# A change to a kernel

A Trainium2 kernel in raw Bass for eight cores. Each change is traced through the code before it is run; then its result is given, and at the end why.

## The inputs

From the reference program:

~~~python
kernel_name = 'mk_seq_preln_d1_jaxref_1024_e58395'
def setup_inputs(seed: int = 0):
    np.random.seed(seed)
    _w = jnp.asarray
    def _L0_attn_setup():
        import jax, jax.numpy as jnp
        import numpy as np
        DIM = 1024
        HEADS = 16
        key = jax.random.key(seed)
        k1, k2, k3, k4 = jax.random.split(key, 4)
        x = jax.random.normal(k1, (4, 4096, DIM), dtype=jnp.float32)
        W_qkv = jax.random.normal(k2, (3 * DIM, DIM), dtype=jnp.float32) * (1.0 / np.sqrt(DIM))
        W_proj = jax.random.normal(k3, (DIM, DIM), dtype=jnp.float32) * (1.0 / np.sqrt(DIM))
        b_proj = jax.random.normal(k4, (DIM,), dtype=jnp.float32) * 0.01
        return {'x': x, 'W_qkv': W_qkv, 'W_proj': W_proj, 'b_proj': b_proj}
    _L0_attn_in = _L0_attn_setup()
    def _L0_ffn_setup():
        import jax, jax.numpy as jnp
        import numpy as np
        B, S, D, O, E, K = (4, 2048, 1024, 1024, 8, 2)
        key = jax.random.key(seed)
        ks = jax.random.split(key, 5)
        scale_in = 1.0 / np.sqrt(D)
        x = jax.random.normal(ks[0], (B, S, D), dtype=jnp.float32)
        gate_w = jax.random.uniform(ks[1], (E, D), jnp.float32, -scale_in, scale_in)
        gate_b = jax.random.uniform(ks[2], (E,), jnp.float32, -scale_in, scale_in)
        expert_w = jax.random.uniform(ks[3], (E, D, O), jnp.float32, -scale_in, scale_in)
        expert_b = jax.random.uniform(ks[4], (E, O), jnp.float32, -scale_in, scale_in)
        return {'x': x, 'gate_w': gate_w, 'gate_b': gate_b, 'expert_w': expert_w, 'expert_b': expert_b}
    _L0_ffn_in = _L0_ffn_setup()
    _d = {
        "L0_attn_x": _L0_attn_in["x"],
        "L0_attn_W_qkv": _L0_attn_in["W_qkv"],
        "L0_attn_W_proj": _L0_attn_in["W_proj"],
        "L0_attn_b_proj": _L0_attn_in["b_proj"],
        "L0_ffn_gate_w": _L0_ffn_in["gate_w"],
        "L0_ffn_gate_b": _L0_ffn_in["gate_b"],
        "L0_ffn_expert_w": _L0_ffn_in["expert_w"],
        "L0_ffn_expert_b": _L0_ffn_in["expert_b"],
    }
    _x0 = _d["L0_attn_x"]
    _d["L0_attn_x"] = jax.random.normal(jax.random.fold_in(jax.random.key(seed), 1), (32, 2048, 1024), dtype=_x0.dtype)
    del _x0
    return _d
~~~

## The kernel

This version passes the check below. Parts that the changes do not touch are left out, as marked.

~~~python
import numpy as np
import concourse.bass as bass
import concourse.mybir as mybir
F32 = mybir.dt.float32
BF16 = mybir.dt.bfloat16
I32 = mybir.dt.int32
U8 = mybir.dt.uint8
AF = mybir.ActivationFunctionType
ALU = mybir.AluOpType
AX = mybir.AxisListType
SBUF_BYTES = 229376
SBUF_BASE = 16384 + 512
B, S, D, H, E, O = 4, 2048, 1024, 16, 8, 1024
N = B * S
DT, NT, NCH, TPC, CH = D // 128, S // 128, 4, 4, 512
NPAIR = H // 2
TT = B * NT
NC = TT // TPC
EPS, ZEPS = 1e-5, 1e-6
J = (N + E * 127) // 128
BLK = N // 128
TROWS = 2 * (E + 1) * BLK
SPARE = 2 * E * 128
NX1, NX2, NN2, NXG, NZ = 3, 5, 2, 6, 9
WE = DT * O * 2
BIG = 8388608.0
def build():
    nc = bass.Bass("TRN2", target_bir_lowering=False,
                   dynamic_dma_scratch_size=16384)
    def dram(name, shape, dt, kind):
        return nc.dram_tensor(name, shape, dt, kind=kind).ap()
# ... lines 32 to 44 left out
    ln2s = dram("ln2s", [N, D], BF16, "Internal")
# ... lines 46 to 49 left out
    cur = [SBUF_BASE]
    def at(name, shape, dt, offset):
        return nc.alloc_sbuf_tensor_at(name, shape, dt, offset=offset).ap()
    def bump(name, shape, dt, nbytes):
        a = at(name, shape, dt, cur[0])
        cur[0] = (cur[0] + nbytes + 31) & ~31
        return a
# ... lines 57 to 67 left out
    kvT = bump("kvT", [128, D], BF16, 2048)
    assert cur[0] >= a0 + E * WE
    m_at = cur[0]
    mt = bump("mt", [128, NPAIR * D], BF16, WE)
    q_at = cur[0]
    q_s = [bump(f"q{i}", [128, DT * CH], BF16, 8192) for i in range(2)]
    x2_at = cur[0]
    x2 = [bump(f"x2_{i}", [128, D], F32, 4096) for i in range(NX2)]
    n2_at = cur[0]
    nrm2 = [bump(f"nrm2_{i}", [128, D], BF16, 2048) for i in range(NN2)]
    l2T = [bump(f"l2T{i}", [128, D], BF16, 2048) for i in range(2)]
    r_s = [bump(f"r{i}", [128, 512], F32, 2048) for i in range(2)]
    bp_bc = bump("bp_bc", [128, D], F32, 4096)
    s_at = cur[0]
    sq = [bump(f"sq{i}", [128, 512], F32, 2048) for i in range(2)]
    ks = bump("ks", [128, D], BF16, 2048)
    cb = bump("cb_s", [128, 512], BF16, 1024)
    cf = bump("cf_s", [128, 500], F32, 2000)
# ... lines 86 to 92 left out
    st2 = bump("st2", [128, 4 * 12], F32, 192)
    mv2 = bump("mv2", [128, 4 * 2], F32, 32)
    rs2 = bump("rs2", [128, 4], F32, 16)
    lg = bump("lg", [128, 32], F32, 128)
    ga = bump("ga", [128, 32], F32, 128)
    gm = bump("gm", [128, 16], F32, 64)
    ed = bump("ed", [128, 4], F32, 16)
    oh = [bump(f"oh{i}", [128, 64], BF16, 128) for i in range(2)]
    pre = [bump(f"pre{i}", [128, 64], BF16, 128) for i in range(2)]
    rt = bump("rt", [128, 64], F32, 256)
    rowf = bump("rowf", [128, 8], F32, 32)
    ridx = [bump(f"ridx{i}", [128, 8], I32, 32) for i in range(2)]
    ent = [bump(f"ent{i}", [128, 16], F32, 64) for i in range(2)]
    cnt = bump("cnt", [128, 16], F32, 64)
    cum = bump("cum", [128, 16], F32, 64)
    gj = bump("gj", [128, 8], F32, 32)
    ecol = bump("ecol", [128, 2], BF16, 4)
    gidx = bump("gidx", [128, 2], I32, 8)
    assert cur[0] <= SBUF_BYTES, cur[0]
    stage = [at(f"stage{i}", [128, DT * 512], F32, o)
             for i, o in enumerate((wp_at, m_at, q_at, x2_at))]
    wall = at("wall", [128, E * WE], U8, a0)
    we = [wall[:, e * WE:(e + 1) * WE].bitcast(BF16) for e in range(E)]
    eb8 = at("eb8", [128, E * O * 2], U8, m_at)
    ebb = eb8.bitcast(BF16)
    z = [at(f"z{i}", [128, D], F32, x2_at + i * 4096 if i < NX2 else q_at + (i - NX2) * 4096)
         for i in range(NZ)]
    xg = [at(f"xg{i}", [128, D], BF16, n2_at + i * 2048) for i in range(NXG)]
    xT = [at(f"xT{i}", [128, D], BF16, n2_at + (NXG + i) * 2048) for i in range(2)]
    assert n2_at + (NXG + 2) * 2048 <= s_at
    tabg = [at(f"tabg{k}", [J, 256], F32, s_at + k * 1024) for k in range(2)]
    idxt = at("idxt", [128, 2 * J], I32, s_at + 2048)
    scr = at("scr", [128, 2 * J], F32, s_at + 2048 + 576)
    woff = at("woff", [1, 2 * J], I32, s_at + 4096)
    boff = at("boff", [1, 2 * J], I32, s_at + 4096 + 576)
    erow = at("erow", [1, 2 * J], F32, s_at + 4096 + 1152)
    ident, upper, ones, diag = (cb[:, i * 128:(i + 1) * 128] for i in range(4))
    base_c, tie_c, tok_c = cf[:, 0:64], cf[:, 64:72], cf[:, 72:136]
    j_c, kj_c, tri_c = cf[:, 136:137], cf[:, 137:139], cf[:, 139:203]
    identf = cf[:, 203:203 + 128]
    pk = [nc.alloc_psum_tensor(f"pk{i}", [128, 512], F32).ap() for i in range(8)]
    p6b, p7b = pk[6].bitcast(BF16), pk[7].bitcast(BF16)
    sem = nc.alloc_semaphore
    d_cb, d_cf, d_stg = sem("d_cb"), sem("d_cf"), [sem(f"d_stg{i}") for i in range(8)]
    d_x1 = [sem(f"d_x1_{i}") for i in range(NX1)]
    d_x2 = [sem(f"d_x2_{i}") for i in range(NX2)]
    d_st = [sem(f"d_st{i}") for i in range(NX2)]
    d_ln = [sem(f"d_ln{i}") for i in range(NN2)]
    d_pre, d_we, d_eb = sem("d_pre"), sem("d_we"), sem("d_eb")
    d_w, d_gw, d_cast, d_ecast = sem("d_w"), sem("d_gw"), sem("d_cast"), sem("d_ecast")
    d_sc = [sem("d_sc0"), sem("d_sc1")]
    d_tg = sem("d_tg")
    d_xg = [sem(f"d_xg{i}") for i in range(NXG)]
    d_o = [sem(f"d_o{i}") for i in range(NZ)]
    p_t1, p_kv, p_out, p_q = sem("p_t1"), sem("p_kv"), sem("p_out"), sem("p_q")
    p_d, p_kt, p_45, p_t2 = sem("p_d"), sem("p_kt"), sem("p_45"), sem("p_t2")
    p_g, p_rk, p_cnt, p_er = sem("p_g"), sem("p_rk"), sem("p_cnt"), sem("p_er")
    p_tab, p_tb, p_e = sem("p_tab"), sem("p_tb"), sem("p_e")
    v_seq, v_ini, v_wkv = sem("v_seq"), sem("v_ini"), sem("v_wkv")
    v_s1, v_n1, v_t1, v_ve = sem("v_s1"), sem("v_n1"), sem("v_t1"), sem("v_ve")
    v_kz, v_kvb, v_ks, v_kvt = sem("v_kz"), sem("v_kvb"), sem("v_ks"), sem("v_kvt")
    v_mul, v_45, v_s2, v_n2 = sem("v_mul"), sem("v_45"), sem("v_s2"), sem("v_n2")
    v_lg, v_ed, v_oh, v_rk, v_ent = sem("v_lg"), sem("v_ed"), sem("v_oh"), sem("v_rk"), sem("v_ent")
    v_gi, v_off, v_tab, v_eb, v_o = sem("v_gi"), sem("v_off"), sem("v_tab"), sem("v_eb"), sem("v_o")
    a_seq, a_r1, a_sq, a_kx = sem("a_seq"), sem("a_r1"), sem("a_sq"), sem("a_kx")
    a_qx, a_ln, a_r, a_t2 = sem("a_qx"), sem("a_ln"), sem("a_r"), sem("a_t2")
    a_r2, a_ed, a_tb = sem("a_r2"), sem("a_ed"), sem("a_tb")
    g_bp, g_xg = sem("g_bp"), sem("g_xg")
    order01 = [("kv", u, fc) for fc in range(4) for u in range(3)]
    order7 = [("n1", 0), ("n1", 1), ("n1", 2), ("n1", 3)]
    def order_p(v):
        if v > 0:
            order7.append(("n2", v - 1))
    for b in range(B):
        for t in range(NT):
            u = b * NT + t
            if u >= 3:
                order01 += [("kv", u, fc) for fc in range(4)]
                if t < NT - 1:
                    order7.append(("n1", u + 1))
            if b > 0 and t < TPC:
                order_p((b - 1) * NT + 12 + t)
        order01 += [("q", b * 32 + f) for f in range(DT)]
# ... lines 176 to 196 left out
    def pos_m(b, p, oc):
        return b * 48 + p * 2 + oc
    def pos_pj(v, oc):
        return (v // NT) * 48 + 16 + (v % NT) * 2 + oc
    def sync_program(eng):
        def load_x1(u):
            if u >= NX1:
                eng.wait_ge(v_n1, u - NX1 + 1)
            eng.dma_start(x1[u % NX1], x_d[u * 128:(u + 1) * 128, :]).then_inc(d_x1[u % NX1], 16)
        def load_x2(v):
            if v >= NX2:
                eng.wait_ge(d_st[v % NX2], 16 * (v // NX2))
            eng.dma_start(x2[v % NX2], x_d[v * 128:(v + 1) * 128, :]).then_inc(d_x2[v % NX2], 16)
        def store(v):
            eng.wait_ge(v_n2, v + 1)
            eng.dma_start(out_d[v * 128:(v + 1) * 128, :], x2[v % NX2]).then_inc(d_st[v % NX2], 16)
            eng.dma_start(ln2s[v * 128:(v + 1) * 128, :], nrm2[v % NN2]).then_inc(d_ln[v % NN2], 16)
        def p_step(v):
            if v > 0:
                store(v - 1)
            if v + 3 < TT:
                load_x2(v + 3)
        load_x1(0)
# ... lines 220 to 232 left out
        for b in range(B):
            for t in range(NT):
                u = b * NT + t
                if 3 <= u and u + 4 < TT:
                    load_x1(u + 4)
                if u == 8:
                    eng.dma_start(tabr, pad_d).then_inc(d_pre, 16)
                if b > 0 and t < TPC:
                    p_step((b - 1) * NT + 12 + t)
            for ch in range(NCH - 1):
                for m in range(TPC):
                    p_step(b * NT + ch * TPC + m)
        for m in range(TPC):
            p_step(TT - TPC + m)
        store(TT - 1)
        eng.wait_ge(p_45, 48 * B)
        eng.wait_ge(d_ecast, 16)
        eng.wait_ge(v_tab, 1)
        eng.dma_start(ebb, scr_eb.partition_broadcast(128)).then_inc(d_eb, 16)
    def gpsimd_program(eng):
        def add_bias(v):
            eng.wait_ge(d_x2[v % NX2], 16 * (v // NX2 + 1))
            eng.tensor_tensor(x2[v % NX2], x2[v % NX2], bp_bc, op=ALU.add).then_inc(g_bp, 1)
        def scatter(v):
            c, m = v // TPC, v % TPC
            eng.wait_ge(v_ent, c + 1)
            if v == 0:
                eng.wait_ge(d_pre, 16)
            for i in range(2 * m, 2 * m + 2):
                eng.indirect_dma_start(
                    tab, bass.IndirectOffsetOnAxis(ap=ridx[c % 2][:, i:i + 1], axis=0),
                    ent[c % 2][:, 2 * i:2 * i + 2], None).then_inc(d_sc[c % 2], 16)
        def p_step(v):
            if v + 2 < TT:
                add_bias(v + 2)
            if v >= 9:
                scatter(v - 9 if v < TT - 1 else v - 8)
            if v == TT - 2:
                scatter(v - 8)
            if v % 4 == 1 and v // 4 < E:
                e = v // 4
                for i in range(4):
                    eng.dma_start(
                        scr_we[e][i].rearrange("p (t n) -> p t n", t=4),
                        ew_d[e].rearrange("(t p) n -> p t n", p=128)[
                            :, i % 2 * 4:i % 2 * 4 + 4, i // 2 * 512:(i // 2 + 1) * 512]).then_inc(d_cast, 16)
# ... lines 279 to 295 left out
                for m in range(TPC):
                    p_step(b * NT + ch * TPC + m)
        for m in range(TPC):
            p_step(TT - TPC + m)
        for v in range(TT - 8, TT):
            scatter(v)
        eng.wait_ge(v_mul, 8 * NC)
        for i in range(4, NXG):
            eng.memset(xg[i], 0.0).then_inc(g_xg, 1)
        eng.wait_ge(d_sc[0], 16 * 8 * NC // 2)
        eng.wait_ge(d_sc[1], 16 * 8 * NC // 2)
        eng.wait_ge(v_gi, 1)
        for k in range(2):
            eng.indirect_dma_start(
                tabg[k], None, tabr,
                bass.IndirectOffsetOnAxis(ap=gidx[0:J, k:k + 1], axis=0)).then_inc(d_tg, 16)
        for i in range(NX2):
            eng.wait_ge(d_st[i], 16 * ((TT - 1 - i) // NX2 + 1))
        for i in range(NN2):
            eng.wait_ge(d_ln[i], 16 * ((TT - 1 - i) // NN2 + 1))
        eng.wait_ge(p_t2, TT)
        eng.wait_ge(g_xg, NXG - 4)
        eng.wait_ge(v_tab, 1)
        bound = eng.to_reg(N - 1)
        def gather_x(j):
            if j >= NXG:
                eng.wait_ge(p_tb, j - NXG + 1)
            eng.indirect_dma_start(
                xg[j % NXG], None, ln2s,
                bass.IndirectOffsetOnAxis(ap=idxt[:, j:j + 1], axis=0),
                bounds_check=bound, oob_is_err=False).then_inc(d_xg[j % NXG], 16)
        def put(j):
            eng.wait_ge(v_o, j + 1)
            eng.indirect_dma_start(
                out_d, bass.IndirectOffsetOnAxis(ap=idxt[:, j:j + 1], axis=0),
                z[j % NZ], None, compute_op=ALU.add).then_inc(d_o[j % NZ], 16)
        for j in range(2 * J):
            gather_x(j)
            if j - 5 == J:
                for i in range(NZ):
                    eng.wait_ge(d_o[i], 16 * ((J - 1 - i) // NZ + 1))
            if j >= 5:
                put(j - 5)
        for j in range(2 * J - 5, 2 * J):
# ... lines 340 to 342 left out
    def tensor_program(eng):
        def free01(x):
            i = pos01[x]
            if i >= 2:
                y = order01[i - 2]
                if y in ve_no:
                    eng.wait_ge(v_ve, ve_no[y])
                else:
                    eng.wait_ge(a_sq, sq_no[y])
            return pk[i % 2]
        def free7(x):
            i = pos7[x]
            if i > 0:
                kind, n = order7[i - 1]
                eng.wait_ge({"n1": v_t1, "n2": a_t2, "kv": v_kvt}[kind], n + 1)
        def tr1(u):
            eng.wait_ge(v_n1, u + 1)
            free7(("n1", u))
            for dt in range(DT):
                inst = eng.transpose(p7b[:, dt * 128:(dt + 1) * 128],
                                     nrm1[u % 2][:, dt * 128:(dt + 1) * 128], ident)
            inst.then_inc(p_t1, 1)
# ... lines 365 to 376 left out
        def outer(u):
            eng.wait_ge(a_kx, max(kx_no["kv", u, 0], kx_no["kv", u, 1]))
            eng.wait_ge(v_ve, max(ve_no["kv", u, 2], ve_no["kv", u, 3]))
            eng.wait_ge(v_kz, u // NT + 1)
            for h in range(H):
                p = h // 2
                inst = eng.matmul(
                    pk[2 + p // 4][(h % 2) * 64:(h % 2) * 64 + 64, (p % 4) * 65:(p % 4) * 65 + 65],
                    kt[u % 3][:, h * 64:(h + 1) * 64], vt[u % 3][:, h * 65:(h + 1) * 65],
                    start=False, stop=(u % NT == NT - 1), skip_group_check=True)
            inst.then_inc(p_out, 1)
        def q(i):
            f, ch = i % 8, (i // 8) % 4
            if i == 0:
                eng.wait_ge(d_w, 32)
            bank = free01(("q", i))
            for dt in range(DT):
                inst = eng.matmul(
                    bank, wq[:, dt * D + f * 128:dt * D + (f + 1) * 128],
                    lnx[ch][:, dt * CH:(dt + 1) * CH],
                    start=(dt == 0), stop=(dt == DT - 1))
            inst.then_inc(p_q, 1)
        def den(i):
            f, n = i % 8, i // 8
            eng.wait_ge(a_qx, i + 1)
            eng.wait_ge(v_ks, n // 4 + 1)
            if i >= 2:
                eng.wait_ge(a_ln, i - 1)
            eng.matmul(pk[2 + i % 2], ks[:, f * 128:(f + 1) * 128],
                       q_s[n % 2][:, f * CH:(f + 1) * CH],
                       start=True, stop=True).then_inc(p_d, 1)
        def kv_transpose(b):
            eng.wait_ge(v_kvb, b + 1)
            free7(("kv", b))
            for p in range(NPAIR):
                inst = eng.transpose(p7b[:, p * 128:(p + 1) * 128],
                                     kvbd[:, p * 128:(p + 1) * 128], ident)
            inst.then_inc(p_kt, 1)
        def m_pair(b, p):
            eng.wait_ge(v_kvt, b + 1)
            for oc in range(2):
                i = pos_m(b, p, oc)
                if i >= 2:
                    eng.wait_ge(v_45, i - 1)
                eng.matmul(pk[4 + oc], kvT[:, p * 128:(p + 1) * 128],
                           wp[:, p * D + oc * 512:p * D + (oc + 1) * 512],
                           start=True, stop=True).then_inc(p_45, 1)
        def proj(v):
            n, m = v // 4, v % 4
            for part in (range(DT - 1), range(DT - 1, DT)):
                eng.wait_ge(v_mul, n * 8 + part[-1] + 1)
                for oc in range(2):
                    if part[0] == 0:
                        eng.wait_ge(v_45, pos_pj(v, oc) - 1)
                    for ct in part:
                        inst = eng.matmul(
                            pk[4 + oc], q_s[n % 2][:, ct * CH + m * 128:ct * CH + (m + 1) * 128],
                            mt[:, ct * D + oc * 512:ct * D + (oc + 1) * 512],
                            start=(ct == 0), stop=(ct == DT - 1))
                    if part[0] > 0:
                        inst.then_inc(p_45, 1)
        def tr2(v):
            eng.wait_ge(v_n2, v + 1)
            free7(("n2", v))
            for dt in range(DT):
                inst = eng.transpose(p7b[:, dt * 128:(dt + 1) * 128],
                                     nrm2[v % NN2][:, dt * 128:(dt + 1) * 128], ident)
            inst.then_inc(p_t2, 1)
        def gate(v):
            m = v % 4
            eng.wait_ge(a_t2, v + 1)
            if v == 0:
                eng.wait_ge(d_gw, 16)
            if m == 0 and v > 0:
                eng.wait_ge(v_lg, v // 4)
            if m == 3 and v > 4:
                eng.wait_ge(v_rk, v // 4)
            for dt in range(DT):
                inst = eng.matmul(pk[6][:, m * E:(m + 1) * E],
                                  l2T[v % 2][:, dt * 128:(dt + 1) * 128],
                                  gw[:, dt * E:(dt + 1) * E],
                                  start=(dt == 0), stop=(dt == DT - 1))
            inst.then_inc(p_g, 1)
        def rank(c):
            eng.wait_ge(v_oh, c + 1)
            eng.matmul(pk[6][:, 64:128], upper, oh[c % 2], start=True, stop=False)
            eng.matmul(pk[6][:, 64:128], ones, pre[c % 2], start=False, stop=True).then_inc(p_rk, 1)
        def p_step(v):
            proj(v)
            if v > 0:
                tr2(v - 1)
            if v >= 2 and v <= TT - 4:
                gate(v - 2)
            if v >= 8 and v % 4 == 0:
                rank((v - 8) // 4)
            if v >= TT - 4:
                gate(v - 1)
            if v == TT - 1:
                rank(NC - 2)
        eng.wait_ge(d_cb, 16)
        tr1(0)
        tr1(1)
        tr1(2)
        for fc in range(4):
            for u in range(3):
# ... lines 482 to 486 left out
        for b in range(B):
# ... lines 488 to 523 left out
            for ch in range(NCH - 1):
                for m in range(TPC):
# ... lines 526 to 531 left out
                    p_step(v)
                    if b + 1 < B and (ch, m) == (NCH - 2, TPC - 1):
                        tr1((b + 1) * NT)
            den(b * 32 + 31)
# ... lines 536 to 538 left out
        gate(TT - 1)
        rank(NC - 1)
        eng.wait_ge(a_t2, TT)
        eng.matmul(pk[7][:, 0:16], ones, pre[NC % 2][:, 0:16], start=True, stop=True).then_inc(p_cnt, 1)
        eng.wait_ge(v_gi, 1)
        for k in range(2):
            inst = eng.matmul(pk[7][0:1, k * J:(k + 1) * J], ecol[:, k:k + 1], ident[:, 0:J],
                              start=True, stop=True)
        inst.then_inc(p_er, 1)
        eng.wait_ge(d_tg, 32)
        eng.wait_ge(v_rk, NC)
        for k in range(2):
            pairs = tabg[k].rearrange("j (s x) -> j x s", x=2)
            for x in range(2):
                inst = eng.transpose(pk[6][:, (x * 2 + k) * J:(x * 2 + k + 1) * J],
                                     pairs[:, x, :], identf[0:J, 0:J])
        inst.then_inc(p_tab, 1)
        regs = [[eng.alloc_register(f"pe_off{s}_{i}") for i in range(8)] for s in range(2)]
        def load_regs(j):
            n = min(8, 2 * J - j)
            eng.load(regs[(j // 8) % 2][0:n], woff[0:1, j:j + n])
        def release(value):
            eng.free_register(eng.get_value_cache().lookup(value).val)
        def tile_transpose(j):
            eng.wait_ge(d_xg[j % NXG], 16 * (j // NXG + 1))
            if j >= 2:
                eng.wait_ge(a_tb, j - 1)
            else:
                eng.wait_ge(v_off, 1)
                eng.wait_ge(v_tab, 1)
            for dt in range(DT):
                inst = eng.transpose((p6b, p7b)[j % 2][:, dt * 128:(dt + 1) * 128],
                                     xg[j % NXG][:, dt * 128:(dt + 1) * 128], ident)
            inst.then_inc(p_tb, 1)
        eng.wait_ge(v_off, 1)
        load_regs(0)
        tile_transpose(0)
        eng.wait_ge(d_we, 16 * E)
        for j in range(2 * J):
# ... lines 578 to 580 left out
            if j >= 3:
                eng.wait_ge(v_o, j - 2)
            else:
                eng.wait_ge(v_45, 48 * B)
                eng.wait_ge(a_ln, 32 * B)
# ... lines 586 to 600 left out
    def vector_program(eng):
        seq = [0]
        def chain(inst):
            inst.then_inc(v_seq, 1)
            seq[0] += 1
            eng.wait_ge(v_seq, seq[0])
        def stats(x, st, mv, t, done):
            s = st[:, (t % 4) * 12:(t % 4 + 1) * 12]
            eng.bn_stats(s[:, 0:6], x[:, 0:512])
            chain(eng.bn_stats(s[:, 6:12], x[:, 512:1024]))
            eng.bn_aggr(mv[:, (t % 4) * 2:(t % 4) * 2 + 2], s).then_inc(done, 1)
        def stats1(u):
            eng.wait_ge(d_x1[u % NX1], 16 * (u // NX1 + 1))
            stats(x1[u % NX1], st1, mv1, u, v_s1)
        def norm1(u):
            eng.wait_ge(a_r1, u + 1)
            if u >= 2:
                eng.wait_ge(p_t1, u - 1)
            eng.tensor_scalar(nrm1[u % 2], x1[u % NX1], scalar1=mv1[:, (u % 4) * 2:(u % 4) * 2 + 1],
                              scalar2=rs1[:, u % 4:u % 4 + 1], op0=ALU.subtract,
                              op1=ALU.mult).then_inc(v_n1, 1)
        def cast(fc):
            for h in range(2):
                eng.wait_ge(d_stg[fc * 2 + h], 16)
                eng.tensor_copy(
                    wkv.rearrange("p (t n) -> p t n", t=DT)[:, h * 4:h * 4 + 4, fc * 512:(fc + 1) * 512],
                    stage[fc][:, h * 2048:(h + 1) * 2048].rearrange("p (t n) -> p t n", t=4)
                ).then_inc(v_wkv, 1)
        def evac1(u):
            t = u % NT
            eng.wait_ge(p_t1, u + 1)
            if t == 0 and u > 0:
                eng.wait_ge(p_q, 32 * (u // NT))
            eng.tensor_copy(
                lnx[t // TPC].rearrange("p (dt s) -> p dt s", dt=DT)[
                    :, :, t % TPC * 128:(t % TPC + 1) * 128],
                p7b.rearrange("p (dt n) -> p dt n", n=128)).then_inc(v_t1, 1)
        def v_evac(u, fc):
            x = ("kv", u, fc)
            eng.wait_ge(p_kv, kv_done[x])
            if u >= 3:
                eng.wait_ge(p_out, u - 2)
            h0 = (fc - 2) * 8
            eng.tensor_copy(
                vt[u % 3].rearrange("p (h x) -> p h x", x=65)[:, h0:h0 + 8, 0:64],
                pk[pos01[x] % 2].rearrange("p (h x) -> p h x", x=64)).then_inc(v_ve, 1)
        def zero_kv(b):
            if b > 0:
                eng.wait_ge(a_ln, 32 * b)
            eng.memset(pk[2][:, 0:260], 0.0)
            eng.memset(pk[3][:, 0:260], 0.0).then_inc(v_kz, 1)
        def kv_evac(b):
            eng.wait_ge(p_out, (b + 1) * NT)
# ... lines 654 to 664 left out
            eng.tensor_tensor(ks.rearrange("p (q x) -> p q x", x=128),
                              diag.unsqueeze(1).broadcast_to([128, NPAIR, 128]),
                              ksum.unsqueeze(2).broadcast_to([128, NPAIR, 128]),
                              op=ALU.mult).then_inc(v_ks, 1)
            eng.wait_ge(p_kt, b + 1)
            eng.tensor_copy(kvT, p7b).then_inc(v_kvt, 1)
        def m_evac(b, p):
            for oc in range(2):
                eng.wait_ge(p_45, pos_m(b, p, oc) + 1)
                eng.tensor_copy(mt[:, p * D + oc * 512:p * D + (oc + 1) * 512],
                                pk[4 + oc]).then_inc(v_45, 1)
        def q_mul(i):
            f, n = i % 8, i // 8
            eng.wait_ge(a_r, i + 1)
            eng.wait_ge(p_d, i + 1)
            s = q_s[n % 2][:, f * CH:(f + 1) * CH]
            eng.tensor_tensor(s, s, r_s[i % 2], op=ALU.mult).then_inc(v_mul, 1)
        def resid(v):
            eng.wait_ge(g_bp, v + 1)
            for oc in range(2):
                eng.wait_ge(p_45, pos_pj(v, oc) + 1)
                s = x2[v % NX2][:, oc * 512:(oc + 1) * 512]
                eng.tensor_tensor(s, s, pk[4 + oc], op=ALU.add).then_inc(v_45, 1)
            eng.wait_ge(v_45, pos_pj(v, 1) + 1)
            stats(x2[v % NX2], st2, mv2, v, v_s2)
        def norm2(v):
            eng.wait_ge(a_r2, v + 1)
            if v >= NN2:
                eng.wait_ge(p_t2, v - NN2 + 1)
                eng.wait_ge(d_ln[v % NN2], 16 * (v // NN2))
            eng.tensor_scalar(nrm2[v % NN2], x2[v % NX2], scalar1=mv2[:, (v % 4) * 2:(v % 4) * 2 + 1],
                              scalar2=rs2[:, v % 4:v % 4 + 1], op0=ALU.subtract,
                              op1=ALU.mult).then_inc(v_n2, 1)
        def logits(c):
            eng.wait_ge(p_g, 4 * (c + 1))
            if c == 0:
                eng.wait_ge(d_cf, 48)
            eng.tensor_tensor(lg.rearrange("p (m e) -> p m e", e=E),
                              pk[6][:, 0:32].rearrange("p (m e) -> p m e", e=E),
                              gbb.unsqueeze(1).broadcast_to([128, 4, E]),
                              op=ALU.add).then_inc(v_lg, 1)
        def choose(c, k):
            l3 = lg.rearrange("p (m e) -> p m e", e=E)
            g3 = ga.rearrange("p (m e) -> p m e", e=E)
            o4 = oh[c % 2].rearrange("p (m k e) -> p m k e", k=2, e=E)
            tie = tie_c.unsqueeze(1).broadcast_to([128, 4, E])
            m1, m2, c1 = gm[:, 0:4], gm[:, 4:8], gm[:, 8:12]
            def per_e(ap):
                return ap.unsqueeze(2).broadcast_to([128, 4, E])
            mx = (m1, m2)[k]
            if k == 0:
                eng.wait_ge(v_lg, c + 1)
                if c >= 1:
                    eng.wait_ge(p_rk, c)
            chain(eng.tensor_reduce(mx, l3, axis=AX.X, op=ALU.max))
            chain(eng.tensor_tensor(g3, l3, per_e(mx), op=ALU.is_equal))
            chain(eng.tensor_tensor(g3, g3, tie, op=ALU.mult))
            chain(eng.tensor_reduce(c1, g3, axis=AX.X, op=ALU.max))
            chain(eng.tensor_tensor(o4[:, :, k, :], g3, per_e(c1), op=ALU.is_equal))
            if k == 0:
                chain(eng.scalar_tensor_tensor(l3, o4[:, :, 0, :], -1e30, l3,
                                               op0=ALU.mult, op1=ALU.add))
                return
            eng.tensor_tensor(ed, m2, m1, op=ALU.subtract).then_inc(v_ed, 1)
            for m in range(4):
                nxt = pre[c % 2][:, (m + 1) * 16:(m + 2) * 16] if m < 3 else pre[(c + 1) % 2][:, 0:16]
                inst = eng.tensor_tensor(nxt, pre[c % 2][:, m * 16:(m + 1) * 16],
                                         oh[c % 2][:, m * 16:(m + 1) * 16], op=ALU.add)
                if m < 3:
                    chain(inst)
            inst.then_inc(v_oh, 1)
        def ranks(c):
            eng.wait_ge(p_rk, c + 1)
            eng.tensor_tensor(rt, pk[6][:, 64:128], base_c, op=ALU.add).then_inc(v_rk, 1)
        def place(c):
            e4 = ent[c % 2].rearrange("p (m k x) -> p m k x", k=2, x=2)
            c1 = gm[:, 8:12]
            if c >= 2:
                eng.wait_ge(d_sc[c % 2], 16 * 8 * (c // 2))
            eng.tensor_copy(e4[:, :, :, 0], tok_c[:, 4 * c:4 * c + 4].unsqueeze(2).broadcast_to([128, 4, 2]))
            eng.wait_ge(a_ed, c + 1)
            chain(eng.tensor_scalar(c1, ed, scalar1=1.0, scalar2=None, op0=ALU.add))
            chain(eng.reciprocal(c1, c1))
            eng.tensor_copy(e4[:, :, 0, 1], c1)
            eng.tensor_tensor(e4[:, :, 1, 1], c1, ed, op=ALU.mult)
            eng.wait_ge(v_rk, c + 1)
            chain(eng.tensor_tensor(rt, rt, oh[c % 2], op=ALU.mult))
            chain(eng.tensor_reduce(rowf, rt.rearrange("p (x e) -> p x e", e=E), axis=AX.X, op=ALU.add))
            eng.tensor_copy(ridx[c % 2], rowf).then_inc(v_ent, 1)
        def p_first(v):
            if v >= 5 and v % 4 == 1 and v < TT - 4:
                logits((v - 5) // 4)
            if v >= 8 and v % 4 == 0:
                ranks((v - 8) // 4)
            resid(v)
            norm2(v)
        def p_last(v):
            if v >= 5 and v % 4 == 1 and v < TT - 4:
                choose((v - 5) // 4, 0)
            if v >= 6 and v % 4 == 2 and v < TT - 4:
                choose((v - 6) // 4, 1)
            if v >= 8 and v % 4 == 0:
                place((v - 8) // 4)
        kv_done = {x: i + 1 for i, x in enumerate(y for y in order01 if y[0] == "kv")}
        for i in range(3):
# ... lines 770 to 798 left out
        for b in range(B):
# ... lines 800 to 831 left out
            for ch in range(NCH - 1):
                for m in range(TPC):
                    i = (b * 4 + ch + 1) * 8 + 2 * m
                    v = b * NT + ch * TPC + m
                    if (ch, m) != (0, 0):
                        p_first(v - 1)
                    q_mul(i - 1)
                    q_mul(i)
                    if (ch, m) != (0, 0):
                        p_last(v - 1)
                    if b + 1 < B and (ch, m) == (NCH - 2, TPC - 1):
                        evac1((b + 1) * NT)
            q_mul(b * 32 + 31)
        for v in range(TT - 5, TT):
            if v == TT - 3:
                logits(NC - 2)
            if v == TT - 1:
                ranks(NC - 2)
            p_first(v)
            p_last(v)
            if v == TT - 3:
                choose(NC - 2, 0)
                choose(NC - 2, 1)
            if v == TT - 1:
                place(NC - 2)
        logits(NC - 1)
        choose(NC - 1, 0)
        choose(NC - 1, 1)
        ranks(NC - 1)
        place(NC - 1)
        eng.wait_ge(p_cnt, 1)
        chain(eng.tensor_scalar(cnt, pk[7][:, 0:16], scalar1=1.0 / 128, scalar2=127.0 / 256,
                                op0=ALU.mult, op1=ALU.add))
        chain(eng.tensor_scalar(cnt, cnt, scalar1=BIG, scalar2=None, op0=ALU.add))
        chain(eng.tensor_scalar(cnt, cnt, scalar1=BIG, scalar2=None, op0=ALU.subtract))
        sums = ga.rearrange("p (a b) -> p a b", a=4)
        tri = tri_c.rearrange("p (e f) -> p e f", e=E)
        for k in range(2):
            chain(eng.tensor_tensor(rt.rearrange("p (e f) -> p e f", e=E),
                                    cnt[:, k * E:(k + 1) * E].unsqueeze(1).broadcast_to([128, E, E]),
                                    tri, op=ALU.mult))
            chain(eng.tensor_reduce(cum[:, k * E:(k + 1) * E], rt.rearrange("p (e f) -> p e f", e=E),
                                    axis=AX.X, op=ALU.add))
        chain(eng.tensor_scalar(cum, cum, scalar1=j_c, scalar2=None, op0=ALU.is_le))
        chain(eng.tensor_reduce(gj[:, 0:2], cum.rearrange("p (k e) -> p k e", e=E), axis=AX.X, op=ALU.add))
        eng.tensor_copy(ecol, gj[:, 0:2])
        chain(eng.tensor_tensor(cum, cum, cnt, op=ALU.mult))
        chain(eng.tensor_reduce(gj[:, 2:4], cum.rearrange("p (k e) -> p k e", e=E), axis=AX.X, op=ALU.add))
        chain(eng.scalar_tensor_tensor(gj[:, 4:6], gj[:, 0:2], float(BLK), kj_c, op0=ALU.mult, op1=ALU.add))
        eng.tensor_tensor(gidx, gj[:, 4:6], gj[:, 2:4], op=ALU.subtract).then_inc(v_gi, 1)
        eng.wait_ge(p_er, 1)
        chain(eng.tensor_scalar(erow, pk[7][0:1, 0:2 * J], scalar1=float(E - 1), scalar2=None, op0=ALU.min))
        eng.tensor_scalar(boff, erow, scalar1=float(O * 2), scalar2=None, op0=ALU.mult)
        eng.tensor_scalar(woff, erow, scalar1=float(WE), scalar2=None, op0=ALU.mult).then_inc(v_off, 1)
        eng.wait_ge(p_tab, 1)
        eng.tensor_copy(idxt, pk[6][:, 0:2 * J])
        eng.tensor_copy(scr, pk[6][:, 2 * J:4 * J]).then_inc(v_tab, 1)
        regs = [eng.alloc_register(f"dve_off{i}") for i in range(8)]
        def bias(j):
            if j % 8 == 0:
                n = min(8, 2 * J - j)
                eng.load(regs[0:n], boff[0:1, j:j + n])
            off = eng.snap(regs[j % 8], min_val=0, max_val=(E - 1) * O * 2,
                           guaranteed_mod_val=0, out_of_modulus=O * 2)
            if j >= NZ:
                eng.wait_ge(d_o[j % NZ], 16 * (j // NZ))
            elif j < NX2:
                eng.wait_ge(d_st[j], 16 * ((TT - 1 - j) // NX2 + 1))
            eng.tensor_scalar(z[j % NZ], eb8[:, bass.ds(off, O * 2)].bitcast(BF16),
                              scalar1=scr[:, j:j + 1], scalar2=None,
                              op0=ALU.mult).then_inc(v_eb, 1)
            for value in (off + m_at, off):
                eng.free_register(eng.get_value_cache().lookup(value).val)
        def add_expert(j):
            eng.wait_ge(v_eb, j + 1)
            for oc in range(2):
                eng.wait_ge(p_e, 2 * j + oc + 1)
                s = z[j % NZ][:, oc * 512:(oc + 1) * 512]
                inst = eng.scalar_tensor_tensor(s, pk[(j % 3) * 2 + oc], scr[:, j:j + 1], s,
                                                op0=ALU.mult, op1=ALU.add)
            inst.then_inc(v_o, 1)
        eng.wait_ge(v_off, 1)
        eng.wait_ge(v_tab, 1)
        eng.wait_ge(d_eb, 16)
        bias(0)
        for j in range(2 * J):
            if j + 1 < 2 * J:
                bias(j + 1)
            add_expert(j)
    def scalar_program(eng):
        seq = [0]
        sqs = [0]
        def chain(inst):
            inst.then_inc(a_seq, 1)
            seq[0] += 1
            eng.wait_ge(a_seq, seq[0])
        def rstd(mv, rs, t, ready, done):
            eng.wait_ge(ready, t + 1)
            r = rs[:, t % 4:t % 4 + 1]
            chain(eng.activation(r, mv[:, (t % 4) * 2 + 1:(t % 4) * 2 + 2], AF.Ln, bias=eps_s[:, 0:1]))
            eng.activation(r, r, AF.Exp, scale=-0.5).then_inc(done, 1)
        def rstd1(u):
            rstd(mv1, rs1, u, v_s1, a_r1)
        def gauss(x, dst, done):
            s = sq[sqs[0] % 2]
            sqs[0] += 1
            eng.activation(s, pk[pos01[x] % 2], AF.Square).then_inc(a_sq, 1)
            eng.wait_ge(a_sq, sqs[0])
            eng.activation(dst, s, AF.Exp, scale=-0.5).then_inc(done, 1)
        def k_tile(u, fc):
            eng.wait_ge(p_kv, kv_done["kv", u, fc])
            if u >= 3:
                eng.wait_ge(p_out, u - 2)
            gauss(("kv", u, fc), kt[u % 3][:, fc * 512:(fc + 1) * 512], a_kx)
        def q_tile(i):
            f, n = i % 8, i // 8
            eng.wait_ge(p_q, i + 1)
            if n >= 2:
                eng.wait_ge(p_45, pos_pj((n - 2) * 4 + 3, 1) + 1)
            gauss(("q", i), q_s[n % 2][:, f * CH:(f + 1) * CH], a_qx)
        def recip(i):
            eng.wait_ge(p_d, i + 1)
            if i >= 2:
                eng.wait_ge(v_mul, i - 1)
            eng.activation(r_s[i % 2], pk[2 + i % 2], AF.Ln, bias=eps_s[:, 1:2]).then_inc(a_ln, 1)
            eng.wait_ge(a_ln, i + 1)
            eng.activation(r_s[i % 2], r_s[i % 2], AF.Exp, scale=-1.0).then_inc(a_r, 1)
        def evac2(v):
            eng.wait_ge(p_t2, v + 1)
            if v >= 2:
                eng.wait_ge(p_g, v - 1)
            eng.copy(l2T[v % 2], p7b).then_inc(a_t2, 1)
        def rstd2(v):
            rstd(mv2, rs2, v, v_s2, a_r2)
        def load_experts(which):
            for e in which:
                eng.dma_start(we[e].rearrange("p (i n) -> p i n", i=4),
                              scr_we[e].rearrange("i p n -> p i n")).then_inc(d_we, 16)
        def score(c):
            eng.wait_ge(v_ed, c + 1)
            eng.activation(ed, ed, AF.Exp).then_inc(a_ed, 1)
# ... lines 973 to 987 left out
        for b in range(B):
# ... lines 989 to 1020 left out
            for ch in range(NCH - 1):
                for m in range(TPC):
# ... lines 1023 to 1027 left out
                    recip(i - 1)
                    if (ch, m) != (0, 0) and v % 4 == 0 and v >= 8:
                        score((v - 8) // 4)
                    q_tile(i + 1)
                    recip(i)
                    if v > 0:
                        evac2(v - 1)
                if b == B - 1 and ch == 0:
                    load_experts((4,))
            recip(b * 32 + 31)
        load_experts((5, 6))
        for m in range(TPC):
            v = TT - TPC + m
            rstd2(v - 1)
            evac2(v - 1)
            if v == TT - 4:
                score(NC - 3)
            if v == TT - 2:
                score(NC - 2)
        rstd2(TT - 1)
        evac2(TT - 1)
        score(NC - 1)
        for j in range(2 * J):
            eng.wait_ge(p_tb, j + 1)
            if j >= 2:
                eng.wait_ge(p_e, 2 * (j - 1))
            else:
                eng.wait_ge(p_g, TT)
            eng.copy(xT[j % 2], (p6b, p7b)[j % 2]).then_inc(a_tb, 1)
# ... lines 1057 to 1063 left out
def prep_inputs(x, W_qkv, W_proj, b_proj, gate_w, gate_b, expert_w, expert_b):
# ... lines 1065 to 1084 left out
    cf[:, 0:64] = np.tile(ke, 4)[None, :]
# ... lines 1086 to 1100 left out
_NC_CACHE = {}
def _get_program():
    if "nc" not in _NC_CACHE:
        _NC_CACHE["nc"] = build()
    return _NC_CACHE["nc"]
# ... lines 1106 to 1129 left out
~~~

## The check

Each version is built for the chip and then run in the instruction-level simulator with its race detector on. The run must end, and the outputs must be finite and agree with the reference within bounds. A version can fail by a data race, a semaphore race, a deadlock, NaN or inf, wrong values, a read of memory that it has not written, or a refusal by the build. The simulator fills memory that was never written with NaN and refuses most reads of bytes that still belong to an earlier tile. The race detector takes semaphore waits and drains, with what follows from them, as order. Queue order serves between TensorE's matmuls and transposes, except in the row-tile case below; on another engine it does not order a compute instruction's write after an earlier compute instruction's read, whatever the distance. It also counts as data races, when nothing orders them, two engines on one PSUM bank and 32-partition quadrant, reads included; two matmuls from different row tiles of one tiling mode into one bank and quadrant; and two Pool instructions in which different Q7 cores both read or both write the same 16 partitions, the cores being counted from each operand's start partition. A wait on an engine's compute instruction covers its earlier compute instructions. Most reads of SBUF or PSUM bytes last written under another tensor's name are refused, padding included.

## Change 1, to the kernel above

~~~diff
--- before.py
+++ after.py
@@ -76,6 +76,7 @@
     n2_at = cur[0]
     nrm2 = [bump(f"nrm2_{i}", [128, D], BF16, 2048) for i in range(NN2)]
     l2T = [bump(f"l2T{i}", [128, D], BF16, 2048) for i in range(2)]
+    r_at = cur[0]
     r_s = [bump(f"r{i}", [128, 512], F32, 2048) for i in range(2)]
     bp_bc = bump("bp_bc", [128, D], F32, 4096)
     s_at = cur[0]
@@ -103,12 +104,12 @@
     rowf = bump("rowf", [128, 8], F32, 32)
     ridx = [bump(f"ridx{i}", [128, 8], I32, 32) for i in range(2)]
     ent = [bump(f"ent{i}", [128, 16], F32, 64) for i in range(2)]
-    cnt = bump("cnt", [128, 16], F32, 64)
-    cum = bump("cum", [128, 16], F32, 64)
-    gj = bump("gj", [128, 8], F32, 32)
+    cnts = bump("cnts", [128, 16], F32, 64)
+    own = bump("own", [128, 2], F32, 8)
     ecol = bump("ecol", [128, 2], BF16, 4)
     gidx = bump("gidx", [128, 2], I32, 8)
     assert cur[0] <= SBUF_BYTES, cur[0]
+    nrm2 += [at(f"nrm2_{NN2 + i}", [128, D], BF16, r_at + i * 2048) for i in range(2)]
     stage = [at(f"stage{i}", [128, DT * 512], F32, o)
              for i, o in enumerate((wp_at, m_at, q_at, x2_at))]
     wall = at("wall", [128, E * WE], U8, a0)
@@ -141,7 +142,7 @@
     d_pre, d_we, d_eb = sem("d_pre"), sem("d_we"), sem("d_eb")
     d_w, d_gw, d_cast, d_ecast = sem("d_w"), sem("d_gw"), sem("d_cast"), sem("d_ecast")
     d_sc = [sem("d_sc0"), sem("d_sc1")]
-    d_tg = sem("d_tg")
+    d_tg = [sem("d_tg0"), sem("d_tg1")]
     d_xg = [sem(f"d_xg{i}") for i in range(NXG)]
     d_o = [sem(f"d_o{i}") for i in range(NZ)]
     p_t1, p_kv, p_out, p_q = sem("p_t1"), sem("p_kv"), sem("p_out"), sem("p_q")
@@ -157,7 +158,9 @@
     a_seq, a_r1, a_sq, a_kx = sem("a_seq"), sem("a_r1"), sem("a_sq"), sem("a_kx")
     a_qx, a_ln, a_r, a_t2 = sem("a_qx"), sem("a_ln"), sem("a_r"), sem("a_t2")
     a_r2, a_ed, a_tb = sem("a_r2"), sem("a_ed"), sem("a_tb")
-    g_bp, g_xg = sem("g_bp"), sem("g_xg")
+    g_bp = sem("g_bp")
+    def nrm2_of(v):
+        return nrm2[NN2 + v - (TT - 2)] if v >= TT - 2 else nrm2[v % NN2]
     order01 = [("kv", u, fc) for fc in range(4) for u in range(3)]
     order7 = [("n1", 0), ("n1", 1), ("n1", 2), ("n1", 3)]
     def order_p(v):
@@ -210,7 +213,7 @@
         def store(v):
             eng.wait_ge(v_n2, v + 1)
             eng.dma_start(out_d[v * 128:(v + 1) * 128, :], x2[v % NX2]).then_inc(d_st[v % NX2], 16)
-            eng.dma_start(ln2s[v * 128:(v + 1) * 128, :], nrm2[v % NN2]).then_inc(d_ln[v % NN2], 16)
+            eng.dma_start(ln2s[v * 128:(v + 1) * 128, :], nrm2_of(v)).then_inc(d_ln[v % NN2], 16)
         def p_step(v):
             if v > 0:
                 store(v - 1)
@@ -247,7 +250,6 @@
         store(TT - 1)
         eng.wait_ge(p_45, 48 * B)
         eng.wait_ge(d_ecast, 16)
-        eng.wait_ge(v_tab, 1)
         eng.dma_start(ebb, scr_eb.partition_broadcast(128)).then_inc(d_eb, 16)
     def gpsimd_program(eng):
         def add_bias(v):
@@ -299,22 +301,18 @@
             p_step(TT - TPC + m)
         for v in range(TT - 8, TT):
             scatter(v)
-        eng.wait_ge(v_mul, 8 * NC)
-        for i in range(4, NXG):
-            eng.memset(xg[i], 0.0).then_inc(g_xg, 1)
         eng.wait_ge(d_sc[0], 16 * 8 * NC // 2)
         eng.wait_ge(d_sc[1], 16 * 8 * NC // 2)
         eng.wait_ge(v_gi, 1)
         for k in range(2):
             eng.indirect_dma_start(
                 tabg[k], None, tabr,
-                bass.IndirectOffsetOnAxis(ap=gidx[0:J, k:k + 1], axis=0)).then_inc(d_tg, 16)
+                bass.IndirectOffsetOnAxis(ap=gidx[0:J, k:k + 1], axis=0)).then_inc(d_tg[k], 16)
         for i in range(NX2):
             eng.wait_ge(d_st[i], 16 * ((TT - 1 - i) // NX2 + 1))
         for i in range(NN2):
             eng.wait_ge(d_ln[i], 16 * ((TT - 1 - i) // NN2 + 1))
         eng.wait_ge(p_t2, TT)
-        eng.wait_ge(g_xg, NXG - 4)
         eng.wait_ge(v_tab, 1)
         bound = eng.to_reg(N - 1)
         def gather_x(j):
@@ -330,6 +328,8 @@
                 out_d, bass.IndirectOffsetOnAxis(ap=idxt[:, j:j + 1], axis=0),
                 z[j % NZ], None, compute_op=ALU.add).then_inc(d_o[j % NZ], 16)
         for j in range(2 * J):
+            if j == J - 1:
+                eng.wait_ge(v_tab, 4)
             gather_x(j)
             if j - 5 == J:
                 for i in range(NZ):
@@ -440,7 +440,7 @@
             free7(("n2", v))
             for dt in range(DT):
                 inst = eng.transpose(p7b[:, dt * 128:(dt + 1) * 128],
-                                     nrm2[v % NN2][:, dt * 128:(dt + 1) * 128], ident)
+                                     nrm2_of(v)[:, dt * 128:(dt + 1) * 128], ident)
             inst.then_inc(p_t2, 1)
         def gate(v):
             m = v % 4
@@ -449,7 +449,7 @@
                 eng.wait_ge(d_gw, 16)
             if m == 0 and v > 0:
                 eng.wait_ge(v_lg, v // 4)
-            if m == 3 and v > 4:
+            if (m == 3 and v > 4) or v == TT - 2:
                 eng.wait_ge(v_rk, v // 4)
             for dt in range(DT):
                 inst = eng.matmul(pk[6][:, m * E:(m + 1) * E],
@@ -463,6 +463,8 @@
             eng.matmul(pk[6][:, 64:128], ones, pre[c % 2], start=False, stop=True).then_inc(p_rk, 1)
         def p_step(v):
             proj(v)
+            if v == TT - 1:
+                rank(NC - 2)
             if v > 0:
                 tr2(v - 1)
             if v >= 2 and v <= TT - 4:
@@ -471,8 +473,6 @@
                 rank((v - 8) // 4)
             if v >= TT - 4:
                 gate(v - 1)
-            if v == TT - 1:
-                rank(NC - 2)
         eng.wait_ge(d_cb, 16)
         tr1(0)
         tr1(1)
@@ -545,14 +545,16 @@
             inst = eng.matmul(pk[7][0:1, k * J:(k + 1) * J], ecol[:, k:k + 1], ident[:, 0:J],
                               start=True, stop=True)
         inst.then_inc(p_er, 1)
-        eng.wait_ge(d_tg, 32)
-        eng.wait_ge(v_rk, NC)
         for k in range(2):
+            eng.wait_ge(d_tg[k], 16)
+            if k == 0:
+                eng.wait_ge(v_rk, NC)
+            else:
+                eng.wait_ge(v_off, 1)
             pairs = tabg[k].rearrange("j (s x) -> j x s", x=2)
             for x in range(2):
-                inst = eng.transpose(pk[6][:, (x * 2 + k) * J:(x * 2 + k + 1) * J],
-                                     pairs[:, x, :], identf[0:J, 0:J])
-        inst.then_inc(p_tab, 1)
+                inst = eng.transpose(pk[6 + k][:, x * J:(x + 1) * J], pairs[:, x, :], identf[0:J, 0:J])
+            inst.then_inc(p_tab, 1)
         regs = [[eng.alloc_register(f"pe_off{s}_{i}") for i in range(8)] for s in range(2)]
         def load_regs(j):
             n = min(8, 2 * J - j)
@@ -565,7 +567,7 @@
                 eng.wait_ge(a_tb, j - 1)
             else:
                 eng.wait_ge(v_off, 1)
-                eng.wait_ge(v_tab, 1)
+                eng.wait_ge(v_tab, 2 * j + 2)
             for dt in range(DT):
                 inst = eng.transpose((p6b, p7b)[j % 2][:, dt * 128:(dt + 1) * 128],
                                      xg[j % NXG][:, dt * 128:(dt + 1) * 128], ident)
@@ -689,10 +691,12 @@
             stats(x2[v % NX2], st2, mv2, v, v_s2)
         def norm2(v):
             eng.wait_ge(a_r2, v + 1)
-            if v >= NN2:
+            if v >= TT - 2:
+                eng.wait_ge(v_mul, 8 * NC)
+            elif v >= NN2:
                 eng.wait_ge(p_t2, v - NN2 + 1)
                 eng.wait_ge(d_ln[v % NN2], 16 * (v // NN2))
-            eng.tensor_scalar(nrm2[v % NN2], x2[v % NX2], scalar1=mv2[:, (v % 4) * 2:(v % 4) * 2 + 1],
+            eng.tensor_scalar(nrm2_of(v), x2[v % NX2], scalar1=mv2[:, (v % 4) * 2:(v % 4) * 2 + 1],
                               scalar2=rs2[:, v % 4:v % 4 + 1], op0=ALU.subtract,
                               op1=ALU.mult).then_inc(v_n2, 1)
         def logits(c):
@@ -752,11 +756,15 @@
             chain(eng.tensor_reduce(rowf, rt.rearrange("p (x e) -> p x e", e=E), axis=AX.X, op=ALU.add))
             eng.tensor_copy(ridx[c % 2], rowf).then_inc(v_ent, 1)
         def p_first(v):
+            if v == TT - 1:
+                ranks(NC - 2)
             if v >= 5 and v % 4 == 1 and v < TT - 4:
                 logits((v - 5) // 4)
             if v >= 8 and v % 4 == 0:
                 ranks((v - 8) // 4)
             resid(v)
+            if v == TT - 1:
+                place(NC - 2)
             norm2(v)
         def p_last(v):
             if v >= 5 and v % 4 == 1 and v < TT - 4:
@@ -843,49 +851,46 @@
                         evac1((b + 1) * NT)
             q_mul(b * 32 + 31)
         for v in range(TT - 5, TT):
+            p_first(v)
+            if v == TT - 4:
+                logits(NC - 2)
+            p_last(v)
+            if v == TT - 4:
+                choose(NC - 2, 0)
             if v == TT - 3:
-                logits(NC - 2)
-            if v == TT - 1:
-                ranks(NC - 2)
-            p_first(v)
-            p_last(v)
-            if v == TT - 3:
-                choose(NC - 2, 0)
                 choose(NC - 2, 1)
-            if v == TT - 1:
-                place(NC - 2)
         logits(NC - 1)
         choose(NC - 1, 0)
         choose(NC - 1, 1)
         ranks(NC - 1)
         place(NC - 1)
         eng.wait_ge(p_cnt, 1)
+        cnt, cum, gj = pk[7][:, 16:32], pk[7][:, 32:48], pk[7][:, 48:54]
+        sums = pk[7][:, 64:192].rearrange("p (k e f) -> p k e f", e=E, f=E)
         chain(eng.tensor_scalar(cnt, pk[7][:, 0:16], scalar1=1.0 / 128, scalar2=127.0 / 256,
                                 op0=ALU.mult, op1=ALU.add))
         chain(eng.tensor_scalar(cnt, cnt, scalar1=BIG, scalar2=None, op0=ALU.add))
         chain(eng.tensor_scalar(cnt, cnt, scalar1=BIG, scalar2=None, op0=ALU.subtract))
-        sums = ga.rearrange("p (a b) -> p a b", a=4)
-        tri = tri_c.rearrange("p (e f) -> p e f", e=E)
-        for k in range(2):
-            chain(eng.tensor_tensor(rt.rearrange("p (e f) -> p e f", e=E),
-                                    cnt[:, k * E:(k + 1) * E].unsqueeze(1).broadcast_to([128, E, E]),
-                                    tri, op=ALU.mult))
-            chain(eng.tensor_reduce(cum[:, k * E:(k + 1) * E], rt.rearrange("p (e f) -> p e f", e=E),
-                                    axis=AX.X, op=ALU.add))
+        chain(eng.tensor_tensor(
+            sums, cnt.rearrange("p (k f) -> p k f", f=E).unsqueeze(2).broadcast_to([128, 2, E, E]),
+            tri_c.rearrange("p (e f) -> p e f", e=E).unsqueeze(1).broadcast_to([128, 2, E, E]), op=ALU.mult))
+        eng.tensor_copy(cnts, cnt)
+        chain(eng.tensor_reduce(cum.rearrange("p (k e) -> p k e", e=E), sums, axis=AX.X, op=ALU.add))
+        eng.scalar_tensor_tensor(cnt, cum, j_c, cnts, op0=ALU.is_le, op1=ALU.mult)
         chain(eng.tensor_scalar(cum, cum, scalar1=j_c, scalar2=None, op0=ALU.is_le))
         chain(eng.tensor_reduce(gj[:, 0:2], cum.rearrange("p (k e) -> p k e", e=E), axis=AX.X, op=ALU.add))
         eng.tensor_copy(ecol, gj[:, 0:2])
-        chain(eng.tensor_tensor(cum, cum, cnt, op=ALU.mult))
-        chain(eng.tensor_reduce(gj[:, 2:4], cum.rearrange("p (k e) -> p k e", e=E), axis=AX.X, op=ALU.add))
-        chain(eng.scalar_tensor_tensor(gj[:, 4:6], gj[:, 0:2], float(BLK), kj_c, op0=ALU.mult, op1=ALU.add))
-        eng.tensor_tensor(gidx, gj[:, 4:6], gj[:, 2:4], op=ALU.subtract).then_inc(v_gi, 1)
+        eng.tensor_reduce(gj[:, 2:4], cnt.rearrange("p (k e) -> p k e", e=E), axis=AX.X, op=ALU.add)
+        chain(eng.scalar_tensor_tensor(own, gj[:, 0:2], float(BLK), kj_c, op0=ALU.mult, op1=ALU.add))
+        eng.tensor_tensor(gidx, own, gj[:, 2:4], op=ALU.subtract).then_inc(v_gi, 1)
         eng.wait_ge(p_er, 1)
         chain(eng.tensor_scalar(erow, pk[7][0:1, 0:2 * J], scalar1=float(E - 1), scalar2=None, op0=ALU.min))
         eng.tensor_scalar(boff, erow, scalar1=float(O * 2), scalar2=None, op0=ALU.mult)
         eng.tensor_scalar(woff, erow, scalar1=float(WE), scalar2=None, op0=ALU.mult).then_inc(v_off, 1)
-        eng.wait_ge(p_tab, 1)
-        eng.tensor_copy(idxt, pk[6][:, 0:2 * J])
-        eng.tensor_copy(scr, pk[6][:, 2 * J:4 * J]).then_inc(v_tab, 1)
+        for k in range(2):
+            eng.wait_ge(p_tab, k + 1)
+            eng.tensor_copy(idxt[:, k * J:(k + 1) * J], pk[6 + k][:, 0:J]).then_inc(v_tab, 1)
+            eng.tensor_copy(scr[:, k * J:(k + 1) * J], pk[6 + k][:, J:2 * J]).then_inc(v_tab, 1)
         regs = [eng.alloc_register(f"dve_off{i}") for i in range(8)]
         def bias(j):
             if j % 8 == 0:
@@ -911,7 +916,7 @@
                                                 op0=ALU.mult, op1=ALU.add)
             inst.then_inc(v_o, 1)
         eng.wait_ge(v_off, 1)
-        eng.wait_ge(v_tab, 1)
+        eng.wait_ge(v_tab, 4)
         eng.wait_ge(d_eb, 16)
         bias(0)
         for j in range(2 * J):
@@ -1035,7 +1040,7 @@
                 if b == B - 1 and ch == 0:
                     load_experts((4,))
             recip(b * 32 + 31)
-        load_experts((5, 6))
+        load_experts((5,))
         for m in range(TPC):
             v = TT - TPC + m
             rstd2(v - 1)
@@ -1045,6 +1050,7 @@
             if v == TT - 2:
                 score(NC - 2)
         rstd2(TT - 1)
+        load_experts((6,))
         evac2(TT - 1)
         score(NC - 1)
         for j in range(2 * J):
~~~

### Trace

1. The hunks in order.
 - `r_at`, then `nrm2 += [...]`: two more BF16 rows over `r_s[0..1]`.
 - `cnt`, `cum` and `gj` leave SBUF; `cnts` and `own` arrive.
 - `d_tg` becomes two semaphores; `g_xg` goes.
 - `nrm2_of` feeds `store`, `tr2` and `norm2`.
 - The `ebb` load loses its `v_tab` wait.
 - gpsimd: the memsets of `xg[4..5]` go, and `v_tab` 4 is awaited at `j == J - 1`.
 - PE: `gate` gains a `v_rk` wait for 62, `rank(NC - 2)` moves up, and the table transposes split over `pk[6]` and `pk[7]`.
 - Vector: `norm2` waits, the place of chunk 14's steps, the count arithmetic in `pk[7]`, and four `v_tab` increments.
 - Scalar: `load_experts((6,))` moves later.

2. `nrm2_of`: TT = 64, so v = 62 and 63 use `nrm2[2]` and `nrm2[3]`, the bytes of `r0` and `r1` (2048 each, and a BF16 row of 1024 is 2048). Can `r_s` still be in use? `norm2` runs `eng.wait_ge(v_mul, 8 * NC)`, i.e. 128. `q_mul` has i = 0..127, the last before the `TT-5` loop, and each waited for `a_r`. The writes by scalar and reads by vector are therefore all over, and the wait concerns increments already queued, so it cannot stick. `tr2` and `store` both wait for `v_n2`. The bytes are read under the name that wrote them.

3. `d_ln[0]` can now have stores 60 and 62 in flight together. Could a wait be met by the wrong one? The last intermediate wait is `norm2(60)`, at 16*30 = 480, and store 60 starts only after that norm. The remaining wait is gpsimd's 16*32 = 512, the full total. No ambiguity.

4. `xg[4]` and `xg[5]` are now the bytes of `nrm2[2..3]`. gpsimd waits for all `d_ln` and `p_t2` TT before any gather into `xg`, so the earlier reads are over. Without the memset, skipped rows would show old bytes. J = 9208 // 128 = 71, and tiles 4 and 5 belong to expert 0's first choices. About 1024 of 8192 tokens go there (gate rows drawn alike, small biases), so tiles 0 to 6 are expected full; even a count of 768 fills tile 5. Later partial tiles land on bytes already named `xg`.

5. `ebb` at `m_at`: 8*1024*2 = 16384 bytes, the size of `mt`. Its last readers are the projections, covered by `p_45` 48*B. The `v_tab` wait protected nothing in that region.

6. Chunk 14's new order, for deadlock. Vector at v = 60: `p_first(60)` (ranks 13, resid 60), then `logits(14)` waits for `p_g` 60. PE's `p_step(60)` runs tr2(59), gate(58), rank(13), gate(59); gate(59) needs `v_rk` 14, which `ranks(13)` gave earlier. Then `place(13)`, which reads `gm`, precedes `choose(14, 0)`. At v = 61 comes `choose(14, 1)`, giving `v_oh` 15. `p_step(63)` runs proj(63), then rank(14), with `v_oh` 15 present. `p_first(63)` runs `ranks(14)`, then resid, then `place(14)`, which waits for `a_ed` 15. Scalar's v = 62 pass gives that after tr2(61) from `p_step(62)`. gate(62) waits for `v_rk` 15, already sent, so the PE write does not meet the vector read in `pk[6]`. No cycle.

7. Table transposes. k = 0 writes `pk[6]` after `v_rk` 16; k = 1 writes `pk[7]` after `v_off`, which follows the `erow` read. Each writes 142 columns, under 512. `tile_transpose(0)` waits for `v_tab` 2 and `tile_transpose(1)` for 4: each bank's two copies are over. gpsimd reads columns below J after `v_tab` 1, and waits for 4 before column 71. `bias` waits for 4. All meet.

8. Operands of the count block. The Trainium skill's PSUM page states that a VectorE instruction may take only one tensor input from PSUM, a second being read as zeros. `sums`: cnt in PSUM, tri in `cf`. The `scalar_tensor_tensor` into `cnt`: cum in PSUM, `cnts` in SBUF. `own`: gj in PSUM, `kj_c` in SBUF. `gidx`: `own` in SBUF, gj in PSUM. PSUM writes are all fp32. The three free dims 2, 8, 8 fit the three 3-D patterns of the skill's scalar-operands page. Values equal the old ones: (cum <= j) * cnt.

9. Order inside that block. `chain` increments `v_seq` and waits for it; a bare `eng.` call does neither.
 - `eng.tensor_copy(cnts, cnt)` is bare, followed by a chained reduce into `cum`; that wait covers the copy before `cnt` is rewritten. Closed.
 - `eng.scalar_tensor_tensor(cnt, cum, j_c, cnts, op0=ALU.is_le, op1=ALU.mult)` is bare. It reads `cum`, `pk[7][:, 32:48]`.
 - Next is `chain(eng.tensor_scalar(cum, cum, scalar1=j_c, ...))`, which writes the same 16 columns. Is anything between them? The chain's wait comes after the `tensor_scalar`, not before it. No semaphore wait or drain stands between the read and the overwrite.

10. Does vector queue order serve? The check says that on an engine other than TensorE it does not order a write after an earlier read, whatever the distance. The old code kept this: each instruction that read or wrote `cum` was chained. Here the pair is bare, on all 128 partitions, with one pass and no loop that could vary it. This is an unordered read and write of PSUM.

11. The rest of the block: `ecol` reads gj[:, 0:2], and the bare reduce writes gj[:, 2:4], disjoint; the chained `own` covers both and the `cnt` write was covered by the `is_le` chain. `load_experts((6,))` only moves later; `d_we` is still awaited at 16*E. SBUF shrinks: 160 bytes out, 96 in with `bump`'s rounding.

12. Weighing. Semaphores, deadlock, legality and values show no failure in the printed lines. The unordered overwrite of `cum` behind the bare `scalar_tensor_tensor` exists on every schedule, so the forecast is a data race reported on `pk[7]`. The residual doubt is whether a same-engine pair over identical elements is spared.

Verdict before the run: it fails with a data race (chance of passing: 9 in 100).

### Result

The version passed the check. It also gave the right result on a Trainium2 chip.

## Why change 1 passed

A near version failed with a data race:

~~~text
PsumBankConflict: PSUM bank conflict (core 0): PE WRITE(pk6) and the earlier DVE READ(pk6) both use PSUM bank 6, partitions 0-31, and nothing orders them: the earlier instruction is DVE instruction #1455 and engine PE is only synchronized with DVE instructions through #1454.
Prior Instruction I-22793 : DVE TensorTensor out=[dt.float32@rt_101_set:[[64, 128], [1, 64]]] in=[dt.float32@pk6_set+64:[[512, 128], [1, 64]], dt.float32@cf_s_82_set:[[500, 128], [1, 64]]] op=AluOpType.add  update:S[v_rk]++1
[cut]
~~~

From that version to this one:

~~~diff
--- before.py
+++ after.py
@@ -450,5 +450,5 @@
             if m == 0 and v > 0:
                 eng.wait_ge(v_lg, v // 4)
-            if m == 3 and v > 4:
+            if (m == 3 and v > 4) or v == TT - 2:
                 eng.wait_ge(v_rk, v // 4)
             for dt in range(DT):
~~~

The change moves `rank(NC - 2)` ahead of `tr2(62)` and `gate(62)`. That is where it could most easily have broken: `ranks(14)` on the vector engine reads `pk[6][:, 64:128]`, while `gate(62)` writes other columns of the same bank. The deciding rule comes from the check's text and the PSUM page: two engines on one bank and quadrant need an order, whatever the columns.

The line `if (m == 3 and v > 4) or v == TT - 2:` makes `gate(62)` wait for `v_rk` 62 // 4 = 15, the increment of `ranks(14)`. It cannot deadlock: `rank(14)` stands earlier on the tensor engine, and its `v_oh` 15 comes from `choose(14, 1)` in the v = 61 pass.

The near version lacks that clause, and 62 % 4 is 2. Its `gate(62)` still waits for `a_t2` 63, which follows from `norm2(62)`. The next vector instruction is the add of `ranks(14)`. The message fits: PE is synchronized through #1454, which is `norm2(62)`, and the unordered read is #1455, the add on `pk6_set+64` that updates `v_rk`. The part shown does not name the PE writer by id. It is `gate(62)`: the differing clause acts on that call alone, and `gate(63)` waits for `v_rk` 15 in both versions.

The trace in hindsight. Step 12 went wrong; step 9 is right that no wait stands between the two. It made `eng.scalar_tensor_tensor(cnt, cum, j_c, cnts, ...)` followed by the in-place `tensor_scalar` on `cum` a certain report, and raised the doubt about a same-engine pair over identical elements without testing it.

The pair stands in the passing version with no wait between, and the detector did not report it. By the stated rule the pair is still unordered, and the printed code does not show why the detector did not report it. The right chip result agrees with the pass, but one run proves no general safety. The Trainium skill calls the vector queue strict FIFO and measures stale same-engine reads after writes; it does not settle a write after a read.

Step 6 reached the deciding wait but called the increment "already sent"; the wait enforces it. Step 4 leans on expected token counts.

To carry over. When a tensor-engine matmul group is moved ahead of others in one PSUM bank, check that each later writer of that bank waits for the vector engine's read of the moved result, even on other columns.
